# A change to a kernel

A Trainium2 kernel in raw Bass. Each change is traced through the code before it is run; then its result is given, and at the end why.

## The inputs

The reference program's inputs, by name, type and shape:

~~~text
L0_attn_x: float32 [4, 512, 256]
L0_attn_Wqkv: float32 [256, 768]
L0_attn_bqkv: float32 [768]
L0_attn_Wout: float32 [256, 256]
L0_attn_bout: float32 [256]
L0_ffn_gate_w: float32 [8, 256]
L0_ffn_gate_b: float32 [8]
L0_ffn_w1: float32 [8, 512, 256]
L0_ffn_b1: float32 [8, 512]
L0_ffn_w2: float32 [8, 256, 256]
L0_ffn_b2: float32 [8, 256]
L1_attn_Wq: float32 [256, 256]
L1_attn_bq: float32 [256]
L1_attn_Wk: float32 [128, 256]
L1_attn_bk: float32 [128]
L1_attn_Wv: float32 [128, 256]
L1_attn_bv: float32 [128]
L1_attn_Wo: float32 [256, 256]
L1_attn_bo: float32 [256]
L1_attn_rand_matrix: float32 [8, 16]
L1_ffn_W1: float32 [1024, 256]
L1_ffn_W2: float32 [256, 1024]
L1_ffn_W3: float32 [1024, 256]
~~~

## The kernel

This version passes the check below. Parts that the changes do not touch are left out, as marked.

~~~python
from contextlib import ExitStack
import numpy as np
import concourse.bass as bass
from concourse import mybir
ALU = mybir.AluOpType
ACT = mybir.ActivationFunctionType
F32 = mybir.dt.float32
F32R = mybir.dt.float32r
F16 = mybir.dt.float16
U32 = mybir.dt.uint32
I32 = mybir.dt.int32
AX_X = mybir.AxisListType.X
P = 128
BATCH, SEQ, D = 4, 512, 256
TOKENS = BATCH * SEQ
TILES = TOKENS // P
BATCH_P = P // BATCH
BT = SEQ // P
KC = D // P
EPS = 1e-5
E, I = 8, 256
# ... lines 22 to 24 left out
H, HD = 16, 16
# ... lines 26 to 30 left out
LIVE = (2 * TOKENS + E * (P - 1)) // P
PAIRS = -(-LIVE // 2)
# ... lines 33 to 35 left out
GATE_P = 32
# ... lines 37 to 40 left out
EARLY = E // 2 + 1
# ... lines 42 to 62 left out
class Norm:
# ... lines 64 to 69 left out
        self.rstd_done = s("rstd_done")
# ... lines 71 to 88 left out
    def stats_first(self, b, tiles, x_block):
        for i in tiles:
            self.nc.vector.bn_stats(self.g.bn6[:, self.slot(b), i, :], x_block(i))
    def stats_last(self, dve, b, tiles, x_block):
        nc, g, q = self.nc, self.g, self.slot(b)
        for i in tiles:
# ... lines 95 to 108 left out
    def normalise_tiles(self, b, tiles, x_block):
        nc, g, q = self.nc, self.g, self.slot(b)
        for i in tiles:
            last = nc.vector.tensor_scalar(self.xn()[:, q, i, :], x_block(i), g.bn2[:, q, i, 0:1],
                                           g.rstd[:, q, i:i + 1], ALU.subtract, ALU.mult)
        return last
    def rstd(self, pool, b):
# ... lines 116 to 120 left out
        nc.gpsimd.tensor_tensor(g.rstd[:, q, :], g.var_eps[:, q, :], g.neg_half[:, 0:BT], ALU.pow) \
            .then_inc(self.rstd_done, 1)
    def rstd_and_shift(self, pool, b, minus_mean, shift, shift_done):
# ... lines 124 to 129 left out
        nc.gpsimd.tensor_tensor(g.rstd[:, q, :], g.var_eps[:, q, :], g.neg_half[:, 0:BT], ALU.pow) \
            .then_inc(self.rstd_done, 1)
        pool.wait_ge(self.rstd_done, b + 1)
        nc.gpsimd.tensor_tensor(shift[:, q, :], minus_mean[:, q, :], g.rstd[:, q, :], ALU.mult) \
            .then_inc(shift_done, 1)
    def normalise_by_scalar(self, act, b, x_block, shift, shift_done):
        nc, g, q = self.nc, self.g, self.slot(b)
        act.wait_ge(shift_done, b + 1)
        for i in range(BT):
            last = nc.scalar.activation(self.xn()[:, q, i, :], x_block(i), ACT.Identity,
                                        bias=shift[:, q, i:i + 1], scale=g.rstd[:, q, i:i + 1])
        last.then_inc(self.xn_done, 1)
    def normalise(self, dve, b, x_block):
        nc, g, q = self.nc, self.g, self.slot(b)
        dve.wait_ge(self.rstd_done, b + 1)
        if not isinstance(b, int) or b >= self.slots:
            dve.wait_ge(self.turned, b - self.slots + 1)
        for i in range(BT):
            last = nc.vector.tensor_scalar(self.xn()[:, q, i, :], x_block(i), g.bn2[:, q, i, 0:1],
                                           g.rstd[:, q, i:i + 1], ALU.subtract, ALU.mult)
        last.then_inc(self.xn_done, 1)
    def turn(self, pe, b, banks, taken=None):
        nc, g, q = self.nc, self.g, self.slot(b)
        pe.wait_ge(self.xn_done, b + 1)
        if not isinstance(b, int) or b >= self.slots:
            pe.wait_ge(taken or self.lo_done, b - self.slots + 1)
        for k in range(KC):
            for i in range(BT):
                last = nc.tensor.transpose(g.ps[:, banks + k, i * P:(i + 1) * P],
                                           self.xn()[:, q, i, k * P:(k + 1) * P], g.ident[:, :])
        last.then_inc(self.turned, 1)
# ... lines 161 to 168 left out
class Choice:
    def __init__(self, nc, sem, g, norm, xt_of, banks):
        self.nc, self.g, self.norm, self.xt_of, self.banks = nc, g, norm, xt_of, banks
# ... lines 172 to 187 left out
    def choose(self, dve, b, bank):
        nc, g = self.nc, self.g
        mine = slice(b * BT, (b + 1) * BT)
        dve.wait_ge(self.logits_ready, b + 1)
        nc.vector.tensor_tensor(g.logits[:, mine, :],
                                g.ps[:, bank, 0:BT * E].rearrange("p (t e) -> p t e", e=E),
                                g.gate_b[:, :].unsqueeze(1).to_broadcast([P, BT, E]), ALU.add) \
            .then_inc(self.logits_added, 1)
        dve.wait_ge(self.logits_added, b + 1)
        for t in range(b * BT, (b + 1) * BT):
            last = nc.vector.max(g.top[:, t, :], g.logits[:, t, :])
        last.then_inc(self.top_done, 1)
        dve.wait_ge(self.top_done, b + 1)
        for t in range(b * BT, (b + 1) * BT):
            last = nc.vector.max_index(g.top_at[:, t, :], g.top[:, t, :], g.logits[:, t, :])
        last.then_inc(self.at_done, 1)
def program(nc, ins, out):
    with ExitStack() as ctx:
# ... lines 206 to 208 left out
        g.ps = ctx.enter_context(nc.psum_tensor("ps", [P, 8, 512], F32))
# ... lines 210 to 217 left out
        g.rstd = sb("rstd", [P, BATCH, BT])
# ... lines 219 to 229 left out
        g.gate_w = sb("gate_w", [P, KC, GATE_P])
        g.gate_b = sb("gate_b", [P, E])
        g.iota = sb("iota", [P, E])
        g.logits = sb("logits", [P, TILES, E])
        g.top = sb("top", [P, TILES, 8])
        g.top_at = sb("top_at", [P, TILES, 8], U32)
        g.low_dram = nc.dram_tensor("low_weights", (E // 2, P, REC_W1 + REC_W2), F32, kind="Internal").ap()
# ... lines 237 to 241 left out
        g.back = nc.alloc_sbuf_tensor_at("back", [P, BATCH, 2, BT, D], F32, offset=nc.sbuf_base + 2 * 3 * D * 4)
        g.back_here = [sem(f"back_here{b}") for b in range(BATCH)]
        g.back_half = sem("back_half")
        g.w_early = nc.alloc_sbuf_tensor_at("w_early", [P, E, REC_W1 + REC_W2], F32R,
                                            offset=nc.sbuf_base + E * (REC_W1 + REC_W2) * 4)
# ... lines 247 to 249 left out
        with ExitStack() as first:
            g.wqkv = upper(first, "wqkv", [P, KC, 3 * D])
            g.wout = upper(first, "wout", [P, KC, D])
# ... lines 253 to 256 left out
        ahead = lambda n, q, shape: nc.alloc_sbuf_tensor_at(f"{n}{q % 2}", shape, F32R, offset=nc.sbuf_top - (q + 1) * one)
# ... lines 258 to 261 left out
        f.xn = nc.alloc_sbuf_tensor_at("xn", [P, 2, BT, D], F32, offset=f.base)
        f.xt = [nc.alloc_sbuf_tensor_at(f"xt{q}", [P, 2, KC, SEQ], F32R, offset=f.base + (q + 1) * 8192) for q in range(2)]
        f.back = nc.alloc_sbuf_tensor_at("back1", [P, 3, 2, BT, D], F32, offset=f.base + 42 * 1024)
# ... lines 265 to 280 left out
        f.norm = Norm(nc, sem, g, "fea_norm", 2)
# ... lines 282 to 301 left out
class Region:
    def __init__(self, nc, ctx, name, size):
        self.nc, self.name = nc, name
        self.base = self.at = nc.sbuf_base
        self.end = self.base + size
        ctx.enter_context(nc.sbuf_tensor(name, [P, size // 4], F32))
    def __call__(self, name, shape, dt=F32):
        tensor = self.nc.alloc_sbuf_tensor_at(f"{self.name}_{name}", shape, dt, offset=self.at)
        self.at += -(-(2 if dt == F16 else 4) * int(np.prod(shape[1:])) // 32) * 32
        assert self.at <= self.end, (self.name, name, self.at - self.end)
        return tensor
    def again(self):
        self.at = self.base
def constants(nc, pool, g, done, gate_cleared):
    nc.gpsimd.memset(g.gate_w[:, :, :], 0.0).then_inc(gate_cleared, 1)
# ... lines 317 to 326 left out
    nc.gpsimd.iota(g.ahead[:, :], [[1, P]], base=0, channel_multiplier=-1, **exact).then_inc(done, 1)
    pool.wait_ge(done, 1)
    nc.gpsimd.tensor_scalar(g.strict[:, :], g.ahead[:, :], 0.0, None, ALU.is_gt)
    nc.gpsimd.tensor_scalar(g.minus_low[:, :], g.row[:, :], float(LO_ROW), -1.0, ALU.is_ge, ALU.mult).then_inc(done, 1)
    pool.wait_ge(done, 2)
    nc.gpsimd.tensor_scalar(g.row_e[:, :], g.minus_low[:, :], float(LO_ROW), None, ALU.mult).then_inc(done, 1)
    pool.wait_ge(done, 3)
    nc.gpsimd.tensor_tensor(g.row_e[:, :], g.row_e[:, :], g.row[:, :], ALU.add).then_inc(done, 1)
# ... lines 335 to 341 left out
        last = nc.vector.scalar_tensor_tensor(out=g.x[:, t, :], in0=f.back[:, b % 3, r, i, :],
                                              scalar=g.route[:, r, t:t + 1], in1=g.x[:, t, :],
                                              op0=ALU.mult, op1=ALU.add)
    last.then_inc(f.combined, 1)
def experts_stage(nc, g, ins, which, x_dram, f):
    with ExitStack() as ctx:
# ... lines 348 to 353 left out
        if which == 0:
# ... lines 355 to 357 left out
            offset = sb("offset", [P, TILES, E])
            free_yet = lambda name, at, shape: nc.alloc_sbuf_tensor_at(f"{tag}_{name}", shape, F16, offset=nc.sbuf_top + at)
# ... lines 360 to 363 left out
        top_atf = sb("top_atf", [P, TILES, 2])
# ... lines 365 to 368 left out
        pos = sb("pos", [P, 2, 2 * TILES])
# ... lines 370 to 379 left out
        AHEAD = 3
# ... lines 381 to 412 left out
        pick = narrow("pick", [P, 2, TILES, E])
# ... lines 414 to 416 left out
        spot = narrow("spot", [P, 2, TILES, E])
# ... lines 418 to 431 left out
        else:
            rec_here = g.early_here[0:E // 2] + [sem(f"rec_here{e}") for e in range(E // 2, E)]
            low_here = g.early_here[E // 2:] + [sem(f"low_here{e}") for e in range(EARLY, E)]
        if which == 0:
            low_stored = sem("low_stored")
        LOADED = E // 2 if which == 1 else 0
# ... lines 438 to 440 left out
        hi_split, lo_split, zeroed = sem("hi_split"), sem("lo_split"), sem("zeroed")
# ... lines 442 to 446 left out
        routed, margin_done, route_done, chosen_done = (
            sem("routed"), sem("margin_done"), sem("route_done"), sem("chosen_done"))
# ... lines 449 to 451 left out
        gathered = [sem(f"gathered{s}") for s in range(AHEAD)]
        scattered = [sem(f"scattered{s}") for s in range(2)]
        x_turned, xhi_done, xlo_done, h_ready = sem("x_turned"), sem("xhi_done"), sem("xlo_done"), sem("h_ready")
        sig_done, gate_done, y_done, y_turned = sem("sig_done"), sem("gate_done"), sem("y_done"), sem("y_turned")
        yhi_done, ylo_done, o_ready, out_done = sem("yhi_done"), sem("ylo_done"), sem("o_ready"), sem("out_done")
        if which == 0:
            norm = Norm(nc, sem, g, "norm", BATCH)
            gate_cleared, gate_here, sums_ps, sums_out, offset_done = (
                sem("gate_cleared"), sem("gate_here"), sem("sums_ps"), sem("sums_out"), sem("offset_done"))
            rows_turned, rows_copied, logits_done = norm.turned, norm.hi_done, norm.lo_done
            gate_ps, gate_out, gate_turned, chosen_by = sem("gate_ps"), sem("gate_out"), sem("gate_turned"), sem("chosen_by")
            xt_of = lambda b: xt[b // 2][:, b % 2, :, :]
        split = lambda t, name: [(t[0][:, k, :], t[1][:, k, :], ins[name][:, k, :]) for k in range(KC)]
        flat = lambda ap: ap.rearrange("p a n -> p (a n)")
        if which == 0:
            jobs = split(g.wqkv, "wqkv") + split(g.wout, "wout")
        else:
            jobs = [(flat(had_r[:, :, :]), later[:, 0:2 * P], flat(ins["had"]))]
            for at in (slice(0, HC // 2), slice(HC // 2, HC)):
                jobs.append((flat(part[0][:, at, :]), flat(part[1][:, at, :]), flat(ins["w2"][:, at, :])))
# ... lines 472 to 476 left out
        h_part = lambda j, half: g.ps[:, 2 * (j % 2):2 * (j % 2) + size(j), :].rearrange(
            "p i (c h f) -> p i c h f", c=IC, h=2)[:, :, :, half, :]
# ... lines 479 to 481 left out
        o_bank = lambda j: g.ps[:, 7 if j < PAIRS - 1 else 0, 0:size(j) * D]
# ... lines 483 to 486 left out
        def _(sp):
            if which == 0:
                for b in range(BATCH):
                    sp.dma_start(g.x[:, b * BT:(b + 1) * BT, :], x_dram[:, b * BT:(b + 1) * BT, :]) \
                        .then_inc(x_here[b], 16)
                    if b == 0:
                        sp.dma_start(g.ident[:, :], ins["ident"]).then_inc(consts, 16)
                        sp.wait_ge(gate_cleared, 1)
                        sp.dma_start(g.gate_w[:, :, 0:E], ins["gate_w"]).then_inc(gate_here, 16)
            def record(e):
                to = f32(w[1 if e < E - LOADED else 0][:, e, :])
                sp.dma_start(to, ins["moe"][e][:, 0:REC_W1 + REC_W2]).then_inc(rec_here[e], 16)
            def stored_low(e):
                sp.dma_start(f32(w[1][:, e, :]), g.low_dram[e - E // 2]).then_inc(low_here[e - E // 2], 16)
# ... lines 501 to 519 left out
            else:
                biases()
                for e in range(E - LOADED, E):
# ... lines 523 to 531 left out
            for j, (hi, _, source) in enumerate(jobs):
# ... lines 533 to 536 left out
                if which == 0 and j == len(jobs) - 1:
                    sp.wait_ge(lo_split, E)
# ... lines 539 to 541 left out
                if which == 1 and j == 1:
                    for b in range(BATCH):
                        mine = slice(b * BT, (b + 1) * BT)
                        sp.dma_start(g.x[:, mine, :], by_sixteens(g.turned_dram[0])[:, mine, :]).then_inc(x_here[b], 16)
            if which == 1:
                sp.dma_start(w3_raw[:, :, :], ins["w3"]).then_inc(w3_here, 16)
            for j in range(PAIRS - 2, PAIRS):
# ... lines 549 to 551 left out
            if which == 0:
                for half, here in ((0, g.back_half), (1, g.back_here[0])):
                    tiles = slice(2 * half, 2 * half + 2)
                    for r in range(2):
                        sp.dma_start(g.back[:, 0, r, tiles, :],
                                     by_tiles(g.made_dram[r * TOKENS:(r + 1) * TOKENS, :], 0)[:, tiles, :]).then_inc(here, 16)
            for b in range(BATCH if which == 1 else 0):
                if b >= 3:
                    sp.wait_ge(f.combined, 2 * (b - 2))
                for r in range(2):
                    rows = g.made_dram[r * TOKENS:(r + 1) * TOKENS, :]
                    mine = by_sixteens(rows)[:, b * BT:(b + 1) * BT, :]
                    sp.dma_start(f.back[:, b % 3, r, :, :], mine).then_inc(f.back_here[b % 3], 16)
        @block.gpsimd
        def _(pool):
            if which == 0:
                constants(nc, pool, g, pool_const, gate_cleared)
# ... lines 569 to 571 left out
            def offsets(b):
# ... lines 573 to 576 left out
                mine = offset[:, b * BT:(b + 1) * BT, :]
                nc.gpsimd.tensor_tensor(mine, gate_sums[:, :].unsqueeze(1).to_broadcast([P, BT, E]),
                                        shift[:, b, :].unsqueeze(2).to_broadcast([P, BT, E]), ALU.mult) \
                    .then_inc(offset_done, 1)
                pool.wait_ge(offset_done, 2 * b + 1)
                nc.gpsimd.tensor_tensor(mine, mine, g.gate_b[:, :].unsqueeze(1).to_broadcast([P, BT, E]), ALU.add) \
                    .then_inc(offset_done, 1)
# ... lines 584 to 597 left out
            at = lambda q, n: bass.IndirectOffsetOnAxis(ap=index[:, q, n:n + 1], axis=0)
            def gather(j):
                if j >= AHEAD:
                    pool.wait_ge(x_turned, j - AHEAD + 1)
                for i in range(size(j)):
                    nc.gpsimd.indirect_dma_start(out=xs[:, j % AHEAD, i, :], out_offset=None, in_=g.xn_dram[:, :],
                                                 in_offset=at(0, 2 * j + i)).then_inc(gathered[j % AHEAD], 16)
            def scatter(j):
                pool.wait_ge(out_done, j + 1)
                for i in range(size(j)):
                    nc.gpsimd.indirect_dma_start(out=g.made_dram[:, :], out_offset=at(1, 2 * j + i),
                                                 in_=made[:, j % 2, i, :], in_offset=None) \
                        .then_inc(scattered[j % 2], 16)
            for j in range(AHEAD):
                gather(j)
            for j in range(PAIRS + 2):
                if j + AHEAD < PAIRS:
                    gather(j + AHEAD)
                if j >= 2:
                    scatter(j - 2)
            if which == 1:
                f.first_norm.rstd(pool, 0)
        @block.tensor
        def _(pe):
# ... lines 622 to 626 left out
            if which == 0:
# ... lines 628 to 642 left out
                def gates(b):
# ... lines 644 to 646 left out
                    for k in range(KC):
                        last = nc.tensor.matmul(g.ps[k * GATE_P:(k + 1) * GATE_P, b, :], g.gate_w[:, k, :],
                                                xt_of(b)[:, k, :], start=True, stop=True)
                    last.then_inc(gate_ps, 1)
                def turn_gates(b):
                    pe.wait_ge(gate_out, b + 1)
                    for i in range(BT):
                        both = slice(0, KC * GATE_P)
                        last = nc.tensor.transpose(g.ps[:, b, i * KC * GATE_P:(i + 1) * KC * GATE_P],
                                                   by_gate[both, b % 2, i * P:(i + 1) * P], g.ident[both, both])
                    last.then_inc(gate_turned, 1)
# ... lines 658 to 703 left out
            def turn(j):
                pe.wait_ge(gathered[j % AHEAD], landed(j, AHEAD))
                for i in range(size(j)):
                    for k in range(KC):
                        last = nc.tensor.transpose(x_bank(j)[:, (i * KC + k) * P:(i * KC + k + 1) * P],
                                                   xs[:, j % AHEAD, i, k * P:(k + 1) * P], g.ident[:, :])
                last.then_inc(x_turned, 1)
            def low_half_of(n):
                pe.wait_ge(lo_split, due[n])
# ... lines 713 to 718 stand in the diff
                                     start=True, stop=False)
                    for k in range(KC):
# ... lines 721 to 728 stand in the diff
                last.then_inc(h_ready, 1)
            def first(j, mine=None, between=None):
                mine = mine or [expert(2 * j + i) for i in range(size(j))]
                pe.wait_ge(xlo_done, j + 1)
                if j >= 2:
                    pe.wait_ge(y_done, j - 1)
                for i in range(size(j)):
                    n = 2 * j + i
                    if i and between:
                        between()
                    nc.tensor.matmul(h_bank(j, i), owner_row[:, n:n + 1].to_broadcast([P, P]), b1_row[:, :],
                                     start=True, stop=False)
                    for k in range(KC):
                        weight = lambda q: w[q][:, bass.ds(mine[i], 1), k * 2 * I:(k + 1) * 2 * I]
                        for a, c in ((0, 0), (1, 0), (0, 1)):
                            last = nc.tensor.matmul(h_bank(j, i), xb[a][:, j % 2, i, k, :], weight(c),
                                                    start=False, stop=(k == KC - 1 and c == 1))
                last.then_inc(h_ready, 1)
                return mine
# ... lines 748 to 756 left out
            def second(j, mine=None):
                mine = mine or [expert(2 * j + i) for i in range(size(j))]
                pe.wait_ge(ylo_done, j + 1)
                if 0 < j < PAIRS - 1:
                    pe.wait_ge(out_done, j)
                for i in range(size(j)):
                    n = 2 * j + i
                    nc.tensor.matmul(o_bank(j)[:, i * D:(i + 1) * D], owner_row[:, n:n + 1].to_broadcast([P, P]),
                                     b2_row[:, :], start=(i == 0), stop=False, skip_group_check=True)
                    for c in range(IC):
                        weight = lambda q: w[q][:, bass.ds(mine[i], 1), REC_W1 + c * D:REC_W1 + (c + 1) * D]
# ... lines 768 to 770 left out
                last.then_inc(o_ready, 1)
            ahead_of = [expert(n) for n in range(2)]
            if which == 0:
                due = [nc.tensor.value_load(halves_due[0:1, n:n + 1], min_val=1, max_val=E) for n in range(4)]
# ... lines 775 to 791 stand in the diff
                        low_half_of(2)
                        low_half_of(3)
                    elif j == 2 and which == 0:
                        pe.wait_ge(lo_split, E)
                    kept.append(first(j, mine))
                if 1 <= j < PAIRS - 1:
                    turn(j + 1)
                if 1 <= j <= PAIRS:
                    turn_y(j - 1)
                if j >= PAIRS - 1:
                    second(j - 2, kept[j - 2 - PAIRS])
                elif j >= 2:
                    second(j - 2)
            if which == 1:
                pe.wait_ge(later_lo, len(jobs))
                pe.wait_ge(y_done, PAIRS)
                for o in range(HC):
                    if o == HC - 2:
                        pe.wait_ge(out_done, PAIRS)
# ... lines 811 to 818 left out
                f.first_norm.turn(pe, 0, 0)
        @block.scalar
        def _(act):
            def high(e):
                act.wait_ge(rec_here[e], 16)
                raw = w[1 if e < E - LOADED else 0]
                nc.scalar.activation(w[0][:, e, :], f32(raw[:, e, :]), ACT.Copy).then_inc(hi_split, 1)
# ... lines 826 to 830 left out
            def tables():
                if which == 0:
                    act.wait_ge(pool_const, 1)
                nc.scalar.activation(blocks_of[:, :, :], g.blocks[:, :].unsqueeze(2).to_broadcast([P, NB, 2 * TILES]),
                                     ACT.Copy)
                nc.scalar.activation(rows_of[:, :, :], g.column[:, :].unsqueeze(2).to_broadcast([P, P, TILES]),
# ... lines 837 to 847 left out
            def copy_gates(b):
                act.wait_ge(gate_ps, b + 1)
                if b >= 2:
                    act.wait_ge(gate_turned, b - 1)
                both = slice(0, KC * GATE_P)
# ... lines 853 to 911 left out
            for j in range(PAIRS + 2):
                if j + 1 < PAIRS:
                    high_x(j + 1)
                if j < PAIRS:
                    sigmoid(j)
                if 1 <= j <= PAIRS:
# ... lines 918 to 922 left out
            if which == 1:
                act.wait_ge(w3_here, 16)
                act.wait_ge(later_lo, len(jobs))
                act.wait_ge(y_done, PAIRS)
# ... lines 927 to 932 left out
        def _(dve):
# ... lines 934 to 937 left out
            def low_weights(e):
                dve.wait_ge(hi_split, e + 1)
                nc.vector.tensor_tensor(w[1][:, e, :], f32(w[1][:, e, :]), f32(w[0][:, e, :]), ALU.subtract) \
# ... lines 941 to 965 stand in the diff
                    nc.vector.tensor_tensor(equal, value, top[:, :, r:r + 1].to_broadcast(some), ALU.is_equal) \
                        .then_inc(chosen_by, 1)
                    dve.wait_ge(chosen_by, done + 2)
                    nc.vector.scalar_tensor_tensor(out=numbered, in0=equal, scalar=-float(E),
                                                   in1=g.iota[:, :].unsqueeze(1).to_broadcast(some),
                                                   op0=ALU.mult, op1=ALU.add).then_inc(chosen_by, 1)
# ... lines 972 to 994 stand in the diff
                                               in1=Y_BANK, op0=ALU.mult, op1=ALU.add).then_inc(b_row, 1)
                nc.vector.scalar_tensor_tensor(out=b2_row[:, :], in0=f32(b2_hi[:, :]), scalar=g.minus_low[:, :],
                                               in1=b2_src[:, :], op0=ALU.mult, op1=ALU.add).then_inc(b_row, 1)
            if which == 0:
                normalise_and_choose()
            if which == 1:
                nc.vector.tensor_tensor(margin[:, :], g.top[:, :, 1], g.top[:, :, 0], ALU.subtract).then_inc(margin_done, 1)
                nc.vector.tensor_copy(top_atf[:, :, :], g.top_at[:, :, 0:2]).then_inc(routed, 1)
                dve.wait_ge(routed, 1)
                for r in range(2):
                    last = nc.vector.tensor_tensor(pick[:, r, :, :], top_atf[:, :, r:r + 1].to_broadcast([P, TILES, E]),
                                                   g.iota[:, :].unsqueeze(1).to_broadcast([P, TILES, E]), ALU.is_equal)
                last.then_inc(routed, 1)
            dve.wait_ge(routed, 2)
            nc.vector.tensor_tensor(chosen[:, :, :], pick[:, 0, :, :], pick[:, 1, :, :], ALU.add) \
                .then_inc(chosen_done, 1)
            nc.vector.memset(count[:, 3, :], 1.0)
            if which == 0:
                nc.vector.tensor_tensor(margin[:, :], top_atf[:, :, 1], top_atf[:, :, 0], ALU.subtract) \
# ... lines 1014 to 1037 left out
            nc.vector.tensor_tensor(place[:, :, :], place[:, :, :], starts.unsqueeze(2).to_broadcast([P, E, TILES]),
                                    ALU.add).then_inc(routed, 1)
            dve.wait_ge(routed, 12)
            for r in range(2):
                last = nc.vector.tensor_tensor(spot[:, r, :, :], pick[:, r, :, :],
# ... lines 1043 to 1045 left out
            nc.vector.tensor_reduce(pos[:, 0, :], spot[:, :, :, :].rearrange("p r t e -> p (r t) e"), AX_X, ALU.add) \
                .then_inc(routed, 1)
            dve.wait_ge(routed, 14)
            nc.vector.tensor_scalar(pos[:, 1, :], pos[:, 0, :], -(P - 1) / 2, ROUND_P, ALU.add, ALU.add) \
                .then_inc(routed, 1)
            dve.wait_ge(routed, 15)
            nc.vector.tensor_scalar(pos_block[:, :], pos[:, 1, :], ROUND_P, None, ALU.subtract).then_inc(routed, 1)
            dve.wait_ge(routed, 16)
            nc.vector.tensor_tensor(pos_row[:, :], pos[:, 0, :], pos_block[:, :], ALU.subtract)
            dve.wait_ge(tables_done, 1)
            nc.vector.tensor_tensor(slot_is[:, :, :], blocks_of[:, :, :],
                                    pos_block[:, :].unsqueeze(1).to_broadcast([P, NB, 2 * TILES]), ALU.is_equal) \
                .then_inc(routed, 1)
            dve.wait_ge(routed, 17)
            nc.vector.tensor_tensor(slot_token[:, :, :], slot_is[:, :, :],
                                    g.token[:, :].unsqueeze(1).to_broadcast([P, NB, 2 * TILES]), ALU.mult)
            for r in range(2):
                mine = slice(r * TILES, (r + 1) * TILES)
# ... lines 1064 to 1070 stand in the diff
            slots = g.ps[:, 1, 0:NB]
            nc.vector.tensor_scalar(index_f[:, 0, :], slots, 0.0, float(TOKENS + 1), ALU.is_lt, ALU.mult)
            nc.vector.tensor_scalar(index_f[:, 6, :], slots, 0.0, float(REAL + 1), ALU.is_lt, ALU.mult)
            nc.vector.scalar_tensor_tensor(out=index_f[:, 1, :], in0=slots, scalar=0.0, in1=g.stand_in[:, :],
# ... lines 1075 to 1087 left out
            nc.vector.tensor_tensor(past[:, :, :], g.blocks[:, :].unsqueeze(2).to_broadcast([P, NB, E]),
                                    ends.unsqueeze(1).to_broadcast([P, NB, E]), ALU.is_ge).then_inc(routed, 1)
# ... lines 1090 to 1093 left out
            dve.wait_ge(routed, 23)
            nc.vector.tensor_copy(owner_i[:, :], owner[:, :])
            if which == 0:
                nc.vector.tensor_scalar(halves_due[:, :], owner[:, :], 1.0, None, ALU.add)
# ... lines 1098 to 1104 stand in the diff
                dve.wait_ge(xhi_done, j + 1)
                nc.vector.tensor_tensor(xb[1][:, j % 2, 0:size(j), :, :].rearrange("p i k s -> p (i k s)"), x_bank(j),
                                        f32(xb[0][:, j % 2, 0:size(j), :, :]).rearrange("p i k s -> p (i k s)"),
                                        ALU.subtract).then_inc(xlo_done, 1)
# ... lines 1109 to 1123 left out
                                        f32(yb[0][:, j % 2, 0:size(j), :, :]).rearrange("p i c s -> p (i c s)"),
                                        ALU.subtract).then_inc(ylo_done, 1)
            def low_later(j):
                dve.wait_ge(later_hi, j + 1)
# ... lines 1128 to 1140 stand in the diff
                    product(j)
                if 1 <= j <= PAIRS:
                    low_y(j - 1)
# ... lines 1144 to 1163 left out
def attention_stage(nc, g, ins):
    with ExitStack() as ctx:
# ... lines 1166 to 1215 left out
        norm = Norm(nc, sem, g, "norm", BATCH)
        after = Norm(nc, sem, g, "after", 2)
# ... lines 1218 to 1223 left out
        SHIFTED = ((0,), (1,), (2, 3))
# ... lines 1225 to 1237 left out
        def at_step(t, offset):
            return [m for m, (_, begin) in enumerate(AFTER) if begin is not None and t == begin + offset]
# ... lines 1240 to 1242 left out
        def _(sp):
# ... lines 1244 to 1258 left out
            def place_shift(w):
                sp.wait_ge(q_out, w + CARRY + 1)
                for a in range(2):
                    at = 64 * a + 3 * HD
                    sp.dma_start(f32(qt[at:at + 1, w % 4, :]), f32(qt[at + 1:at + 2, (w + CARRY) % 4, :])) \
# ... lines 1264 to 1288 left out
        def _(pool):
# ... lines 1290 to 1295 left out
            norm.rstd(pool, 0)
            pool.wait_ge(consts, CONSTS)
            def biased(b):
# ... lines 1299 to 1301 left out
                nc.gpsimd.tensor_tensor(rows, rows, bout[:, :].unsqueeze(1).to_broadcast([P, BT, D]), ALU.add) \
                    .then_inc(x_biased, 1)
            def swapped(n):
# ... lines 1305 to 1309 left out
                for s in range(2):
                    last = nc.gpsimd.tensor_tensor(
                        dst[:, :, s, :], src[:, :, 1 - s, :],
                        rope_s[:, n % BT, s * HALF:(s + 1) * HALF].unsqueeze(1).to_broadcast([P, 2 * H, HALF]),
                        ALU.mult)
                last.then_inc(b_done, 1)
            def low(n):
# ... lines 1317 to 1319 left out
                for s, (stack, hi, lo) in enumerate(((q_stack, 0, 1), (k_stack, 0, 2))):
# ... lines 1321 to 1334 left out
            norm.rstd(pool, 1)
            for t in range(ALL + LAG + 1):
# ... lines 1337 to 1340 left out
                if front < BATCH:
# ... lines 1342 to 1359 left out
                    elif u == 20 and b + 2 < BATCH:
                        norm.rstd(pool, b + 2)
                if t in RSTD_AT:
                    after.rstd(pool, RSTD_AT[t])
            after.rstd(pool, BATCH - 1)
        @block.tensor
        def _(pe):
# ... lines 1367 to 1386 left out
            def project_v(b, i, bank):
                for q, (k, a, c) in enumerate(STEPS_K):
# ... lines 1389 to 1391 left out
            def project_b_v():
                pe.wait_ge(bv_lo_done, 1)
                for q, (k, a, c) in enumerate(STEPS_K):
# ... lines 1395 to 1397 left out
            def turn_stack(w, stack, bank, done):
# ... lines 1399 to 1403 left out
                last.then_inc(done, 1)
# ... lines 1405 to 1416 left out
            def scores(t):
# ... lines 1418 to 1421 left out
                for a in range(2):
                    if t:
                        pe.wait_ge(max_done, 2 * t + a - 1)
                    at, col = slice(64 * a, 64 * a + 3 * HD), 0
                    for i in SCORES[step]:
                        n = (i + 1) * P
                        last = nc.tensor.matmul(g.ps[:, a, col:col + n], qt[at, w % 4, i * P:n], kt[at, w % 4, 0:n],
# ... lines 1429 to 1431 left out
            def shifted(t):
# ... lines 1433 to 1435 left out
                for a in range(2):
                    if t:
                        pe.wait_ge(exp_done, 2 * t + a - 1)
                    at, col = slice(64 * a, 64 * a + 3 * HD + 1), 0
                    for j in SHIFTED[step]:
                        n = SEQ - j * P
                        last = nc.tensor.matmul(g.ps[:, 2 + a, col:col + n], kt[at, w % 4, j * P:(j + 1) * P],
                                                qt[at, w % 4, j * P:SEQ], start=True, stop=True)
# ... lines 1444 to 1479 left out
            def project_half(b, half, bank):
                pe.wait_ge(clo_done, 2 * b + 2)
                steps = [(k, a, c) for k in range(KC) for a, c in ((0, 0), (0, 1), (1, 0))]
                for i in range(2):
                    t = 2 * half + i
                    for q, (k, a, c) in enumerate(steps):
# ... lines 1486 to 1488 left out
            def project_last(k, half, bank):
                pe.wait_ge(clo_done, 2 * LAST + k + 1)
                for i in range(2):
                    t = 2 * half + i
# ... lines 1493 to 1498 left out
            def turn_after(m):
# ... lines 1500 to 1505 left out
                after.turn(pe, m, bank_of(m), after.hi_done)
# ... lines 1507 to 1661 left out
        def _(act):
# ... lines 1663 to 1704 left out
            def exponentials(t):
                w, step = t // STEPS, t % STEPS
                n = sum(SEQ - j * P for j in SHIFTED[step])
                at = part(SHIFTED[step][0])
# ... lines 1709 to 1800 left out
        def _(dve):
            tiles = lambda b: (lambda i: g.x[:, b * BT + i, :])
            def normalise(b):
                dve.wait_ge(norm.rstd_done, b + 1)
# ... lines 1805 to 1810 left out
            def low_x(b, k, bank):
                dve.wait_ge(xhi_done, 2 * b + k + 1)
                nc.vector.tensor_tensor(xt[1][:, k, :], g.ps[:, bank, :], f32(xt[0][:, k, :]), ALU.subtract) \
                    .then_inc(xlo_done, 1)
# ... lines 1815 to 1856 left out
            def normalise_group(q, bank):
# ... lines 1858 to 1862 left out
                mine = inv_sum[:, q, :].rearrange("p (i c) -> p i c", i=BT)
                nc.vector.reciprocal(mine, sums[:, :, :, HD]).then_inc(inv_done, 1)
# ... lines 1865 to 1872 left out
            def add(b, half, bank):
                dve.wait_ge(x_biased, b + 1)
                dve.wait_ge(out_ps, 2 * b + half + 1)
# ... lines 1876 to 1885 left out
            def after_piece(m, piece):
# ... lines 1887 to 1892 left out
                elif piece == BT + 2:
                    dve.wait_ge(after.rstd_done, m + 1)
                    may_overwrite(m)
                    after.normalise_tiles(m, range(0, 2), tiles(m))
                elif piece == BT + 3:
                    after.normalise_tiles(m, range(2, BT), tiles(m)).then_inc(after.xn_done, 1)
# ... lines 1899 to 1901 left out
            def add_back(b, half):
# ... lines 1903 to 1906 left out
                for r in range(2):
                    if r:
                        dve.wait_ge(combined, 4 * b + 2 * half + 1)
# ... lines 1910 to 2028 left out
            for half in range(2):
                add(LAST, half, 2 + half)
                dve.wait_ge(x_added, 2 * LAST + half + 1)
# ... lines 2032 to 2035 left out
            dve.wait_ge(after.rstd_done, BATCH)
            may_overwrite(LAST)
            after.normalise_tiles(LAST, range(BT), tiles(LAST)).then_inc(after.xn_done, 1)
            choice.choose(dve, LAST, bank_of(LAST) + 1)
def hadamard_stage(nc, g, ins, which, out, stored, f):
    with ExitStack() as ctx:
# ... lines 2042 to 2060 left out
        norm = f.first_norm if which == 0 else f.next_norm
# ... lines 2062 to 2070 left out
        def _(sp):
# ... lines 2072 to 2089 left out
            if which == 1:
                rows = out.rearrange("b s d -> (b s) d")
                for m in range(BATCH):
                    sp.wait_ge(x_added, m + 1)
                    tiles = slice(m * BT, (m + 1) * BT)
# ... lines 2095 to 2125 left out
        def _(pe):
            def turn(b):
                if b >= 2:
                    pe.wait_ge(x_added, b - 1)
                norm.turn(pe, b, pair(b))
            def first(n):
                b, c = n // HC, n % HC
                if n >= 2:
                    pe.wait_ge(y_done, n - 1)
                if c == 0:
                    pe.wait_ge(norm.lo_done, b + 1)
                for half, w in enumerate((g.w1, g.w3)):
                    for k in range(KC):
                        for q, (a, low) in enumerate(((0, 0), (0, 1), (1, 0))):
                            last = nc.tensor.matmul(g.ps[:, bank(n, half), :], w[a][:, k, c * P:(c + 1) * P],
                                                    xt[low][:, b % 2, k, :], start=(k == 0 and q == 0),
                                                    stop=(k == KC - 1 and q == 2))
                last.then_inc(both_ps, 1)
            def second(n):
# ... lines 2145 to 2148 left out
                for i in range(BT):
                    o = g.ps[:, pair(b) + i // 2, (i % 2) * D:(i % 2 + 1) * D]
                    at = slice(i * P, (i + 1) * P)
# ... lines 2152 to 2280 left out
def features_stage(nc, g, ins, f):
# ... lines 2282 to 2291 left out
    with ExitStack() as ctx:
# ... lines 2293 to 2323 left out
        norm, next_norm = f.norm, f.next_norm
# ... lines 2325 to 2376 left out
        def _(pe):
# ... lines 2378 to 2386 left out
            def turn(gr):
                pe.wait_ge(tables_done, gr + 1)
                norm.turn(pe, gr, 0)
# ... lines 2390 to 2398 left out
            def tile(t):
                gr, i = t // BT, t % BT
                at = slice(i * P, (i + 1) * P)
# ... lines 2402 to 2436 left out
            for s in STEPS:
# ... lines 2438 to 2440 left out
                mine, piece = values_of(s)
# ... lines 2442 to 2484 left out
        def _(act):
# ... lines 2486 to 2514 left out
            def values(gr):
# ... lines 2516 to 2518 left out
                mine = v[:, BT * (gr % 2):BT * (gr % 2) + BT, :, :]
# ... lines 2520 to 2534 left out
            for s in STEPS:
# ... lines 2536 to 2549 left out
                mine, piece = values_of(s)
# ... lines 2551 to 2564 left out
        def _(dve):
# ... lines 2566 to 2610 left out
            def weigh(t):
# ... lines 2612 to 2615 left out
                nc.vector.tensor_tensor(
                    wv_prod[:, t % 2, :, :, :],
                    sums[:, t % 2, :, :].unsqueeze(3).to_broadcast([P, HKV, H, HD]),
                    v[:, t % 8, :, :].unsqueeze(2).to_broadcast([P, HKV, H, HD]), ALU.mult).then_inc(prod_done, 1)
# ... lines 2620 to 2711 left out
~~~

## The check

Each version is built for the chip and then run in the instruction-level simulator with its race detector on. The run must end, and the outputs must be finite and agree with the reference within bounds. A version can fail by a data race, a semaphore race, a deadlock, NaN or inf, wrong values, a read of memory that it has not written, or a refusal by the build. The simulator fills memory that was never written with NaN and refuses most reads of bytes that still belong to an earlier tile. The race detector takes semaphore waits and drains, with what follows from them, as order. Queue order serves between TensorE's matmuls and transposes, except in the row-tile case below; on another engine it does not order a compute instruction's write after an earlier compute instruction's read, whatever the distance. It also counts as data races, when nothing orders them, two engines on one PSUM bank and 32-partition quadrant, reads included; two matmuls from different row tiles of one tiling mode into one bank and quadrant; and two Pool instructions in which different Q7 cores both read or both write the same 16 partitions, the cores being counted from each operand's start partition. A wait on an engine's compute instruction covers its earlier compute instructions. Most reads of SBUF or PSUM bytes last written under another tensor's name are refused, padding included.

## Change 1, to the kernel above

~~~diff
--- before.py
+++ after.py
@@ -713,6 +713,9 @@
             def first_by_halves(mine, between):
                 pe.wait_ge(xlo_done, 1)
                 pe.wait_ge(hi_split, E)
+                if which == 1:
+                    for here in low_here:
+                        pe.wait_ge(here, 16)
                 weight = lambda i, q, k: w[q][:, bass.ds(mine[i], 1), k * 2 * I:(k + 1) * 2 * I]
                 for i in range(2):
                     nc.tensor.matmul(h_bank(0, i), owner_row[:, i:i + 1].to_broadcast([P, P]), b1_row[:, :],
@@ -721,8 +724,11 @@
                         for a in range(2):
                             nc.tensor.matmul(h_bank(0, i), xb[a][:, 0, i, k, :], weight(i, 0, k), start=False, stop=False)
                 between()
+                if which == 1:
+                    pe.wait_ge(lo_split, E - LOADED)
                 for i in range(2):
-                    low_half_of(i)
+                    if which == 0:
+                        low_half_of(i)
                     for k in range(KC):
                         last = nc.tensor.matmul(h_bank(0, i), xb[0][:, 0, i, k, :], weight(i, 1, k),
                                                 start=False, stop=(k == KC - 1))
@@ -775,17 +781,10 @@
             turn(0)
             pe.wait_ge(b_row, 2)
             spin(nc, g, 0, 6)
-            if which == 1:
-                pe.wait_ge(hi_split, E)
-                pe.wait_ge(lo_split, E - LOADED)
-                for here in low_here:
-                    pe.wait_ge(here, 16)
             kept = []
             for j in range(PAIRS + 2):
-                if j == 0 and which == 0:
+                if j == 0:
                     first_by_halves(ahead_of, lambda: turn(1))
-                elif j == 0:
-                    first(0, ahead_of, lambda: turn(1))
                 elif j < PAIRS:
                     mine = [expert(2 * j + i) for i in range(size(j))]
                     if j == 1 and which == 0:
@@ -941,25 +940,30 @@
                     .then_inc(lo_split, 1)
             def choose(b):
                 choice.choose(dve, b, b)
-            def logits(b):
-                dve.wait_ge(gate_turned, b + 1)
-                dve.wait_ge(offset_done, 2 * b + 2)
-                for k, other in enumerate((offset, g.logits)):
-                    if k:
-                        dve.wait_ge(logits_done, 2 * b + 1)
-                    for i in range(BT):
-                        t, at = b * BT + i, (i * KC + k) * GATE_P
-                        last = nc.vector.scalar_tensor_tensor(out=g.logits[:, t, :], in0=g.ps[:, b, at:at + E],
-                                                              scalar=g.rstd[:, b, i:i + 1], in1=other[:, t, :],
-                                                              op0=ALU.mult, op1=ALU.add)
-                    last.then_inc(logits_done, 1)
-            def choose_best(half):
-                mine = slice(half * TILES // 2, (half + 1) * TILES // 2)
-                some = [P, TILES // 2, E]
-                value, top, at = g.logits[:, mine, :], top_atf[:, mine, :], pos[:, 0, mine]
-                equal, numbered = spot[:, 0, mine, :], spot[:, 1, mine, :]
-                dve.wait_ge(logits_done, 4 * half + 4)
-                done = 10 * half
+            def logits(half):
+                dve.wait_ge(gate_turned, 2 * half + 2)
+                dve.wait_ge(norm.rstd_done, 2 * half + 2)
+                mine = slice(2 * half, 2 * half + 2)
+                tiles = slice(2 * half * BT, (2 * half + 2) * BT)
+                part_of = lambda k: g.ps[:, mine, 0:BT * KC * GATE_P].rearrange(
+                    "p b (t k e) -> p b t k e", t=BT, k=KC)[:, :, :, k, 0:E]
+                value = g.logits[:, tiles, :].rearrange("p (b t) e -> p b t e", b=2)
+                terms = spot[:, 0, tiles, :].rearrange("p (b t) e -> p b t e", b=2)
+                by = g.rstd[:, mine, :].unsqueeze(3).to_broadcast([P, 2, BT, E])
+                nc.vector.tensor_tensor(value, part_of(0), by, ALU.mult)
+                nc.vector.tensor_tensor(terms, part_of(1), by, ALU.mult).then_inc(logits_done, 1)
+                dve.wait_ge(logits_done, 3 * half + 1)
+                nc.vector.tensor_tensor(value, value, terms, ALU.add).then_inc(logits_done, 1)
+                dve.wait_ge(offset_done, 4 * half + 4)
+                dve.wait_ge(logits_done, 3 * half + 2)
+                nc.vector.tensor_tensor(g.logits[:, tiles, :], g.logits[:, tiles, :], offset[:, tiles, :], ALU.add) \
+                    .then_inc(logits_done, 1)
+            def choose_best():
+                some = [P, TILES, E]
+                value, top, at = g.logits[:, :, :], top_atf[:, :, :], pos[:, 0, 0:TILES]
+                equal, numbered = spot[:, 0, :, :], spot[:, 1, :, :]
+                dve.wait_ge(logits_done, 6)
+                done = 0
                 for r in range(2):
                     nc.vector.tensor_reduce(top[:, :, r], value, AX_X, ALU.max).then_inc(chosen_by, 1)
                     dve.wait_ge(chosen_by, done + 1)
@@ -972,23 +976,22 @@
                     dve.wait_ge(chosen_by, done + 3)
                     nc.vector.tensor_reduce(at, numbered, AX_X, ALU.min).then_inc(chosen_by, 1)
                     dve.wait_ge(chosen_by, done + 4)
-                    last = nc.vector.tensor_tensor(pick[:, r, mine, :], numbered, at.unsqueeze(2).to_broadcast(some),
+                    last = nc.vector.tensor_tensor(pick[:, r, :, :], numbered, at.unsqueeze(2).to_broadcast(some),
                                                    ALU.is_equal)
                     if r == 0:
                         last.then_inc(chosen_by, 1)
                         dve.wait_ge(chosen_by, done + 5)
-                        nc.vector.scalar_tensor_tensor(out=value, in0=pick[:, 0, mine, :], scalar=-1e30,
+                        nc.vector.scalar_tensor_tensor(out=value, in0=pick[:, 0, :, :], scalar=-1e30,
                                                        in1=value, op0=ALU.mult, op1=ALU.add).then_inc(chosen_by, 1)
                         done += 6
                         dve.wait_ge(chosen_by, done)
-                last.then_inc(routed, 1)
+                last.then_inc(routed, 2)
             def normalise_and_choose():
                 for b in range(BATCH):
                     stats(b)
                 for half in range(2):
-                    logits(2 * half)
-                    logits(2 * half + 1)
-                    choose_best(half)
+                    logits(half)
+                choose_best()
             def bias_rows():
                 dve.wait_ge(b_hi, 2)
                 nc.vector.scalar_tensor_tensor(out=b1_row[:, :], in0=f32(b1_hi[:, :]), scalar=g.minus_low[:, :],
@@ -1064,7 +1067,7 @@
                 nc.vector.tensor_tensor(slot_row[:, r, :, :], rows_of[:, :, :],
                                         pos_row[:, mine].unsqueeze(1).to_broadcast([P, P, TILES]), ALU.is_equal) \
                     .then_inc(spread, 1)
-            GAP = 2 if which == 0 else 1
+            GAP = 1
             for e in range(GAP):
                 low_weights(e)
             dve.wait_ge(tokens_ps, 1)
@@ -1098,7 +1101,7 @@
             nc.vector.tensor_scalar(owner_row[:, :], owner[:, :], g.row_e[:, :], None, ALU.is_equal) \
                 .then_inc(owner_done, 1)
             bias_rows()
-            BEFORE = GAP if which == 0 else E - LOADED
+            BEFORE = GAP if which == 0 else E - LOADED - 1
             for e in range(GAP, BEFORE):
                 low_weights(e)
             def low_x(j):
@@ -1128,13 +1131,20 @@
                 hi, lo, _ = jobs[j]
                 nc.vector.tensor_tensor(lo, later[:, 0:hi.shape[1]], f32(hi), ALU.subtract).then_inc(later_lo, 1)
             if which == 0:
-                for e in range(GAP, GAP + 3):
+                dve.wait_ge(gathered[0], 16)
+                for e in (GAP, GAP + 1):
                     low_weights(e)
-            low_x(0)
-            for e in range(BEFORE + (3 if which == 0 else 0), E - LOADED):
-                low_weights(e)
+                low_x(0)
+                for e in (GAP + 2, GAP + 3):
+                    low_weights(e)
+                low_x(1)
+                for e in range(GAP + 4, E):
+                    low_weights(e)
+            else:
+                low_x(0)
+                low_weights(E - LOADED - 1)
             for j in range(PAIRS + 2):
-                if j + 1 < PAIRS:
+                if j + 1 < PAIRS and (j or which == 1):
                     low_x(j + 1)
                 if j < PAIRS:
                     gate(j)
~~~

### Trace

1. Hunks in order.
   - PE `first_by_halves`: for `which == 1` it adds waits on `low_here` and, after `between()`, on `lo_split` at E - LOADED; `low_half_of` is kept for stage 0 only.
   - PE preamble and loop: the stage 1 waits before `kept` go, and j == 0 takes `first_by_halves` in both stages.
   - DVE `logits(half)`: works on banks 2*half and 2*half+1, with `g.rstd`, `offset`, `g.logits` and `spot[:, 0]` as scratch; `logits_done` rises by 3 per half.
   - DVE `choose_best()`: one pass over 16 tiles, and `routed` rises by 2 at the end.
   - GAP becomes 1; BEFORE for stage 1 becomes 3.
   - DVE ordering: stage 0 gains `dve.wait_ge(gathered[0], 16)`, and `low_x(1)` moves ahead of the loop. Stage 1 does `low_x(0)` and then `low_weights(3)`.

2. Stage 1 low halves on PE. LOADED = 4, so DVE makes w[1] for e = 0..3 and DMAs bring e = 4..7. `low_here` is `g.early_here[4:]` plus semaphores for e = 5, 6, 7. `stored_low(e)` raises `low_here[e - 4]` by 16 once. PE waits for all of these before its first matmul, and reads w[1] only after `lo_split` >= 4. DVE order: `low_weights(0)`, then 1 and 2 (range(1, 3)), then `low_x(0)`, then 3. That is four increments in total. The w[0] reads follow `pe.wait_ge(hi_split, E)`, and xb[1] is covered by `xlo_done` >= 1. Later `first(j)` and `second(j)` follow on PE, behind the same waits. Every operand has its wait.

3. Could stage 1 deadlock? PE needs `xlo_done` 1, which `low_x(0)` supplies from `xhi_done` 1, itself from `turn(0)`. `between()` is `turn(1)` and needs only `gathered[1]`, whose gather is issued in the first AHEAD = 3. `low_weights(3)` needs `hi_split` 4, from ACT. None of the printed waits points back to PE's `lo_split` wait. `kept` starts at j = 1 as before, and its negative indices -3..-1 pick the last three pairs. Closed on the printed lines.

4. `logits(half)` shapes. `part_of(k)` is banks [2], t [4] at step 64, e [8] at step 1. `turn_gates` puts column i*64 + k*32 + e in bank b, so the address matches the old `(i * KC + k) * GATE_P`. `by` is [P, 2, 4, 8] from rstd [P, 2, 4]. `value` and `terms` cover tiles 0..7 or 8..15, also as [P, 2, 4, 8]. Each instruction has at most one PSUM tensor input, legal by the Trainium skill's PSUM page, and the output is in SBUF.

5. Counts in `logits`. Half 0: `terms` makes 1, awaited as 1; the add makes 2, awaited as 2; the offset add makes 3. Half 1: awaits 4 and 5, ends at 6. `choose_best` awaits 6. The first product has no increment, but the wait on the second covers it. `offset_done` rises by 2 per b, so 4 and 8 cover both batches of a half. `rstd_done` is 2 and 4, one increment per b. `gate_turned` is 2 and 4. The algebra is unchanged: (p0 + p1) * rstd + offset.

6. Does another reader of `norm.lo_done`, the same semaphore as `logits_done`, break? `Norm.turn` awaits it only for b >= slots; slots is BATCH = 4 and b < 4. Other readers are left out. On printed lines this closes.

7. Is `spot` precise enough for `terms`? The declaration of `narrow` is left out. The later code puts positions into `spot`, reduces them to `pos` and subtracts whole blocks; positions reach about 39*128 = 4992, which fp16 could not hold exactly. That points to F32, though the hidden declaration cannot be confirmed. `terms` of half 0 is read before `logits_done` 2 and `equal` overwrites it only after 6. No hazard.

8. `choose_best`. `at` is `pos[:, 0, 0:16]` inside 32. r = 0 runs `chosen_by` 1..6, `done` becomes 6, and r = 1 awaits 7..10. `pick[:, 0]` is covered by 5. The final `then_inc(routed, 2)` meets `dve.wait_ge(routed, 2)`, the total the two halves gave before. The rest of the `routed` numbering is kept.

9. Stage 0 weights. Order: 0, then 1, 2, `low_x(0)`, 3, 4, `low_x(1)`, 5, 6, 7: eight increments, each in e order, so `low_half_of` values still mean e + 1. At j = 0 the loop skips `low_x(1)`, and at j = 1 does `low_x(2)`: every x once. Does `low_x(1)` ahead of `low_weights(5..7)` close a cycle? It awaits `xhi_done` 2, which ACT gives from `high_x(1)` at its j = 0, after PE's `turn(1)`. PE reaches `turn(1)` inside `between()` before any `low_half_of`, needing `hi_split` 8 and `xlo_done` 1. No printed cycle.

10. The new wait on `gathered[0]`: what raises it? `gather(0)` on Pool runs `for i in range(size(j))`, each with `.then_inc(gathered[j % AHEAD], 16)`. TOKENS = 2048, so LIVE = (4096 + 1016) // 128 = 39 and PAIRS = 20; pair 0 is full (PE's halves loop runs `range(2)`), so size(0) = 2. Two indirect DMAs raise the semaphore from 0 to 32, and nothing on Pool waits between them. DVE awaits 16, half of the total.

11. Can either DMA meet that wait? Both are on one queue, but the Trainium skill's DMA page states that completion is not FIFO, that two DMAs through the same engine are not ordered, and that two in flight on one semaphore let the later one's engine increments fill the count of the earlier. So 16 can come from DMA 0, from DMA 1 or from a mixture. PE's wait is `landed(j, AHEAD)`, whose definition is left out; it guards both tiles i = 0, 1, so it has to stand at the whole 32 for pair 0. The new wait stands at an intermediate value. The existing code gives several separately awaited DMAs or groups of DMAs a semaphore of their own: `x_here[b]`, `rec_here[e]`, `back_half` beside `back_here[0]`.

12. Does it matter that DVE reads nothing of `xs` after that wait? No data hazard arises, since `low_x(0)` has its own `xhi_done` wait and values stay right. Yet the check counts a wait that different increments can meet as a fault in itself. `gather(3)`, raising the same semaphore again, awaits `x_turned` 1, so only the first two DMAs compete. The two DMAs are issued in every run, and no printed line orders one's completion before the other.

13. Weighing. The PE waits, logits, routing counts and weight order close on printed lines; `spot`'s dtype is a small unseen risk. The wait at 16 under two unordered +16 DMAs is present on every schedule and comes in stage 0. The forecast is a semaphore race on `gathered[0]`.

Verdict before the run: it fails with a semaphore race (chance of passing: 10 in 100).

### Result

The version failed with a semaphore race.

~~~text
SemaphoreRace: DVE (I-3980) waits for semaphore $147 moe0_gathered0 >= 16, which can be met by Pool (I-218) (incremented it to 16) and also by Pool (I-221) (incremented it to 32): on hardware the wait may pass after either.
~~~

## Trying a fix

Steps 10 to 12 found it: DVE (I-3980) is `dve.wait_ge(gathered[0], 16)`, and Pool (I-218) and Pool (I-221) are the two DMAs of `gather(0)`, raising $147 to 16 and 32. The added wait has to stand at the full 32.

~~~diff
--- before.py
+++ after.py
@@ -1132,5 +1132,5 @@
                 nc.vector.tensor_tensor(lo, later[:, 0:hi.shape[1]], f32(hi), ALU.subtract).then_inc(later_lo, 1)
             if which == 0:
-                dve.wait_ge(gathered[0], 16)
+                dve.wait_ge(gathered[0], 16 * size(0))
                 for e in (GAP, GAP + 1):
                     low_weights(e)
~~~

`size(0)` is 2, so DVE now waits for 32, which needs both DMAs. The next raise, from `gather(3)`, follows `x_turned` 1, likely behind a PE wait at 32, so it is ordered after the counted increments. Both DMAs are issued without any later DVE step, so no cycle is added. The remaining risk is a second fault that the first one hid, in the regrouped logits or in left-out readers of their semaphores; steps 4 to 9 found none. Chance of passing: 84 in 100.

The patched version passed the check.

The run confirms that DVE's wait at 32 is met only by both DMAs of `gather(0)`; the patched version was not run on a chip. The patch cures the fault and keeps the pacing. DVE now also waits for the second tile to land, data it does not read. "has to stand at the full 32" is too strong: a semaphore of its own for the awaited event would also do. The order of `gather(3)` rests on the left-out `landed`.

## Why change 1 failed

The check's message gives the deciding rule: a wait that either of two increments can meet is a race. The DMA page of the Trainium skill supports it: two DMAs in flight on one semaphore can fill each other's count. Before the change no printed DVE line waited on `gathered[0]`; of the printed waits only PE's did, at `landed(j, AHEAD)`.

The DVE work printed next after the wait, `low_weights` and `low_x`, is guarded by `hi_split` and `xhi_done` and never reads `xs`. An early pass on a chip would therefore shift timing only, so only the checker objects here (not run on a chip).

The trace in hindsight. The forecast was right. Steps 10 and 11 decided it, and step 12 rightly separated the absent data hazard from the semaphore fault. Step 11 inferred the value of `landed(j, AHEAD)` from a left-out definition, step 7 inferred the dtype behind `narrow`, and steps 3, 6 and 9 closed on printed lines only. The patched version keeps the PE waits, `logits`, `choose_best` and the weight order and passes, so the doubts on `spot`, on other readers of `norm.lo_done` and on a cycle are settled for the check.

To carry over. When a wait on a DMA semaphore is added, count every DMA that can raise it before the waiter passes: a threshold below the total of unordered DMAs in flight is a semaphore race, even if the wait only paces work.
